# A change to a kernel

A Trainium2 kernel in raw Bass. Each change is traced through the code before it is run; then its result is given, and at the end why.

## The kernel

This version passes the check below. Parts that the changes do not touch are left out, as marked.

~~~python
from contextlib import ExitStack
import concourse.bass as bass
from concourse import mybir
F32 = mybir.dt.float32
BF16 = mybir.dt.bfloat16
ALU = mybir.AluOpType
ACT = mybir.ActivationFunctionType
P = 128
B, T, D = 4, 1024, 128
TAPS = 4
DI, S = 256, 16
NB = DI // P
HALF = 512
NH = T // HALF
CH = 128
NCH = T // CH
CT = B * CH
E0, F0, SH = 16, 64, 352
SB = -(-SH // P)
U0 = E0 * F0 // P + SB
PE_ = 20
L, E1, F1 = 4, 4, 512
FB = F1 // P
EPS = 1e-5
NEVER = -3.0e38
def program(nc, A, out):
    dram = lambda n: A[n]
    with ExitStack() as top:
        def sbuf(name, shape, dt=F32, ctx=top):
            return ctx.enter_context(nc.sbuf_tensor(name, shape, dt))
        def psum(name, shape, dt=F32, ctx=top):
            return ctx.enter_context(nc.psum_tensor(name, shape, dt))
        def sem(name):
            return top.enter_context(nc.semaphore(name))
        X = sbuf("X", [P, B, TAPS - 1 + T])
# ... lines 36 to 40 left out
def mamba(nc, A, ctx, X, ident, sem):
    def sbuf(name, shape, dt=F32):
        return ctx.enter_context(nc.sbuf_tensor(name, shape, dt))
    PAD = TAPS - 1
# ... lines 45 to 79 left out
    acc_y = ctx.enter_context(nc.psum_tensor("acc_y", [P, NB, NH, HALF], F32))
    acc_b = ctx.enter_context(nc.psum_tensor("acc_b", [P, NH, HALF], F32))
    acc_c = ctx.enter_context(nc.psum_tensor("acc_c", [P, NH, HALF], F32))
# ... lines 83 to 115 left out
    NS = NB * S
    with nc.Block() as block:
# ... lines 118 to 158 left out
            def conv(b):
                for h in range(NH):
                    mm = nc.tensor.matmul(acc_c[:, h, :], w_in[:, P:2 * P],
                                          X[:, bass.ds(b, 1), PAD + h * HALF:PAD + (h + 1) * HALF],
                                          start=True, stop=True)
                mm.then_inc(in_done, 1)
                for h in range(NH):
                    for k in range(TAPS):
                        mm = nc.tensor.matmul(acc_b[:, h, :], w_tap[:, k, :],
                                              X[:, bass.ds(b, 1), k + h * HALF:k + (h + 1) * HALF],
                                              start=(k == 0), stop=(k == TAPS - 1))
                mm.then_inc(conv_done, 1)
            def project(b):
                def z(j, acc):
                    for h in range(NH):
                        mm = nc.tensor.matmul(acc[:, h, :], w_in[:, DI + j * P:DI + (j + 1) * P],
                                              X[:, bass.ds(b, 1), PAD + h * HALF:PAD + (h + 1) * HALF],
                                              start=True, stop=True)
                    mm.then_inc(z_done, 1)
# ... lines 178 to 195 left out
                def b_rows(s_, first):
                    if not first:
                        pe.wait_ge(b_copied, b * (S + 2) + s_ + 1)
                    for h in range(NH):
                        mm = nc.tensor.matmul(acc_b[:, h, :], pick[:, bass.ds(s_, 1), :],
                                              parts[:, h * HALF:(h + 1) * HALF], start=True, stop=True)
                    mm.then_inc(b_done, 1)
                def c_rows(s_):
                    pe.wait_ge(weighed_done, b * NS + s_ * 2 + 2)
                    for h in range(NH):
                        mm = nc.tensor.matmul(acc_c[:, h, :], pick[:, bass.ds(s_ + S, 1), :],
                                              parts[:, h * HALF:(h + 1) * HALF], start=True, stop=True)
                    mm.then_inc(c_done, 1)
# ... lines 209 to 232 left out
            def leave(b):
                for h in range(NH):
                    for j in range(NB):
                        mm = nc.tensor.matmul(acc_y[:, 0, h, :], w_out[:, j, :], du[:, j, h * HALF:(h + 1) * HALF],
                                              start=(j == 0), stop=(j == NB - 1))
                    mm.then_inc(out_done, 1)
# ... lines 239 to 252 left out
        def _(act):
            act.wait_ge(loaded, 13 * 16)
            nc.scalar.activation(a_exp[:, :, :], a_log[:, :, :], ACT.Exp).then_inc(a_exp_done, 1)
            with act.Fori(0, B) as b:
# ... lines 257 to 275 left out
                def b_copy(s_, slot, first):
                    act.wait_ge(b_done, b * (S + 2) + s_ + 1)
                    if not first:
                        act.wait_ge(drive_done, b * NS + s_ * 2 + 1)
                    nc.scalar.copy(b_row[:, slot, :], acc_b[:, :, :].rearrange("p h t -> p (h t)")).then_inc(b_copied, 1)
                b_copy(0, 0, True)
                act.preload_act_table(ACT.Exp)
# ... lines 283 to 294 left out
        def _(dve):
# ... lines 296 to 301 left out
            for j in range(NB):
                nc.vector.tensor_scalar(d_diag[:, j, :], ident[:, :], d_par[:, j:j + 1], None, ALU.mult).then_inc(prep, 1)
            dve.sem_inc(scan_done, 2 * NB)
            dve.sem_inc(drive_done, 3)
            dve.sem_inc(b_copied, 1)
            dve.sem_inc(weighed_done, 2)
            dve.sem_inc(summed, 2)
            dve.sem_inc(x_added, 1)
            def conv(b):
                v = acc_c[:, :, :].rearrange("p h t -> p (h t)")
                dve.wait_ge(in_done, b + 1)
                nc.vector.tensor_scalar(conv1[:, :], v, conv_w1[:, TAPS - 1:TAPS], None, ALU.mult).then_inc(taps_done, 1)
                for lag in range(1, TAPS):
                    dve.wait_ge(taps_done, b * TAPS + lag)
                    nc.vector.scalar_tensor_tensor(out=conv1[:, lag:], in0=v[:, 0:T - lag],
                                                   scalar=conv_w1[:, TAPS - 1 - lag:TAPS - lag], in1=conv1[:, lag:],
                                                   op0=ALU.mult, op1=ALU.add).then_inc(taps_done, 1)
            def project(b):
                dve.wait_ge(ssm_done, b + 1)
# ... lines 321 to 330 left out
                for j, acc in ((0, acc_y[:, 1, :, :]), (1, acc_b[:, :, :])):
                    dve.wait_ge(soft_abs, b * NB + (j + 1))
                    nc.vector.tensor_scalar(delta[:, j, :], acc.rearrange("p h t -> p (h t)"), b_dt[:, j:j + 1], 0.0,
                                            ALU.add, ALU.max).then_inc(dt_taken, 1)
                    dve.wait_ge(soft_exp, b * NB + (j + 1))
                    nc.vector.tensor_scalar(t_abs[:, j, :], t_exp[:, j, :], 1.0, None, ALU.add).then_inc(soft_inc, 1)
                    dve.wait_ge(soft_inc, b * NB + (j + 1))
                    nc.vector.scalar_tensor_tensor(out=t_abs[:, j, :], in0=t_abs[:, j, :], scalar=-1.0, in1=t_exp[:, j, :],
                                                   op0=ALU.add, op1=ALU.subtract).then_inc(soft_step, 1)
            def scan(b):
                for j in range(NB):
                    dve.wait_ge(soft_fixed, b * NB + (j + 1))
                    dve.wait_ge(soft_ln, b * NB + (j + 1))
                    nc.vector.tensor_tensor(delta[:, j, :], delta[:, j, :], t_ln[:, j, :], ALU.add).then_inc(delta_done, 1)
                    dve.wait_ge(delta_done, b * NB + (j + 1))
                    nc.vector.tensor_tensor(du[:, j, :], delta[:, j, :], xd[:, j, :], ALU.mult).then_inc(du_done, 1)
                with dve.Fori(0, S // 2) as sp_:
                    for k in range(2):
                        for j in range(NB):
# ... lines 350 to 353 left out
                            nc.vector.tensor_tensor_scan(state[:, j, :], decay[:, NB * k + j, :], drive[:, NB * k + j, :], 0.0,
                                                         ALU.mult, ALU.add).then_inc(scan_done, 1)
                        for j in range(NB):
                            n = b * NS + sp_ * 4 + (2 * k + j)
# ... lines 358 to 368 left out
            def leave(b):
                for h in range(NH):
                    x_h = X[:, bass.ds(b, 1), PAD + h * HALF:PAD + (h + 1) * HALF].rearrange("p o t -> p (o t)")
                    dve.wait_ge(out_done, b * NH + (h + 1))
                    nc.vector.tensor_tensor(x_h, x_h, acc_y[:, 0, h, :], ALU.add).then_inc(x_added, 1)
            conv(0)
            project(0)
# ... lines 376 to 382 left out
def after_mamba(nc, A, ctx, X, ident, sem, out):
    def sbuf(name, shape, dt=F32):
        return ctx.enter_context(nc.sbuf_tensor(name, shape, dt))
    def psum(name, shape, dt=F32):
        return ctx.enter_context(nc.psum_tensor(name, shape, dt))
    ones = sbuf("ones", [P, P])
    scratch = sbuf("scratch", [P, 1])
    mean_w = sbuf("mean_w", [P, P])
    minus_half = sbuf("minus_half", [P, B])
    w_router0 = sbuf("w_router0", [P, E0])
# ... lines 393 to 408 left out
    crest0 = sbuf("crest0", [P, B, E0])
    combT0 = sbuf("combT0", [96, CT], BF16)
    share = sbuf("share", [P, CT])
    res0 = sbuf("res0", [P, CT])
    mid_x = sbuf("mid_x", [P, CT])
    x2 = sbuf("x2", [P, CT])
    xtok = sbuf("xtok", [P, NCH, B, D])
    silu = sbuf("silu", [P, CT])
    hid0 = sbuf("hid0", [P, CT])
    hid0w = sbuf("hid0w", [P, 2, CT])
    w_ih = sbuf("w_ih", [P, P])
    w_hh = sbuf("w_hh", [PE_ + 2, P])
    hist = sbuf("hist", [PE_ + 2, B, CH + 1])
    hprev = sbuf("hprev", [PE_ + 2, B, CH])
    gate_t = sbuf("gate_t", [P, B])
    cand = sbuf("cand", [32, B])
    keep = sbuf("keep", [64, B])
    add_c = sbuf("add_c", [64, B])
    cell = sbuf("cell", [64, B])
    cell_t = sbuf("cell_t", [96, B])
    w_mu = sbuf("w_mu", [PE_ + 2, 4])
    w_mub = sbuf("w_mub", [PE_ + 2, 4, P])
    steps = sbuf("steps", [P, 2, T])
    icol = sbuf("icol", [P, NCH])
    causal = sbuf("causal", [P, (2 * NCH - 1) * CH], BF16)
    mw = sbuf("mw", [P, 2, CT])
    mdrive = sbuf("mdrive", [P, CT])
    mu = sbuf("mu", [P, B, CH + 1])
    esig = sbuf("esig", [P, CT])
    at_a = sbuf("at_a", [P, CT])
    at_b = sbuf("at_b", [P, CT])
    xl = sbuf("xl", [P, 2, CT])
    xhat = sbuf("xhat", [P, CT])
    comb_b = sbuf("comb_b", [P, E1, CT])
    hid1 = sbuf("hid1", [P, 2, CT])
    weighted = sbuf("weighted", [P, 2, CT])
    at_z, at_q, at_w, at_m, at_s = weighted, xhat, hid1, comb_b, xl
    ss = sbuf("ss", [P, B])
    rnorm = sbuf("rnorm", [P, B])
    rtok = sbuf("rtok", [P, B, D])
    stats = sbuf("stats", [P, B, 6])
    mv = sbuf("mv", [P, B, 2])
    vtok = sbuf("vtok", [P, B])
    rstd_t = sbuf("rstd_t", [P, B])
    ntok = sbuf("ntok", [P, B, D])
    w1 = sbuf("w1", [P, L * E1, F1])
    w2 = sbuf("w2", [P, L * E1 * FB, D])
    w_router1 = sbuf("w_router1", [P, L * E1])
    b_router1 = sbuf("b_router1", [P, L, B, E1])
    ln_g = sbuf("ln_g", [P, L * E1])
    ln_b = sbuf("ln_b", [P, L * E1])
    b1 = sbuf("b1", [P, L * E1 * FB])
    b1f = sbuf("b1f", [P, L * E1 * FB])
    b2 = sbuf("b2", [P, L * E1])
    pick1 = sbuf("pick1", [96, E1, P], BF16)
    logit1 = sbuf("logit1", [P, B, 16])
    left1 = sbuf("left1", [P, B, 16])
    top1 = sbuf("top1", [P, B, 8])
    mid1 = sbuf("mid1", [P, B, 1])
    arg1 = sbuf("arg1", [P, B, E1])
    tanh1 = sbuf("tanh1", [P, B, E1])
    half1 = sbuf("half1", [P, B, E1])
    mask1 = sbuf("mask1", [P, B, E1])
    comb1 = sbuf("comb1", [P, B, E1])
    comb3_1 = sbuf("comb3_1", [P, B, 96], BF16)
    crest1 = sbuf("crest1", [P, B, E1])
    combT1 = sbuf("combT1", [96, CT], BF16)
    x3 = sbuf("x3", [P, CT])
    result = sbuf("result", [P, CT])
    p_gates = psum("p_gates", [P, B, CH])
    p_hid = psum("p_hid", [P, 2, CT])
    p_acc1 = psum("p_acc1", [P, CT])
    p_misc1 = psum("p_misc1", [P, CT])
    p_gate = psum("p_gate", [P, CT])
    p_up = psum("p_up", [P, CT])
    p_acc0 = psum("p_acc0", [P, CT])
    class Norm:
        def __init__(self, name, misc, small, centred, square):
            self.misc, self.small = misc, small
            self.centred, self.square = centred, square
            self.var = sbuf(name + "_var", [P, B])
            self.rstd = sbuf(name + "_rstd", [P, B])
            self.src_ready = sem(name + "_src_ready")
            self.mean_done = sem(name + "_mean_done")
            self.centred_done = sem(name + "_centred_done")
            self.square_done = sem(name + "_square_done")
# ... lines 495 to 499 left out
    n0 = Norm("n0", p_gate, p_up, hid0, silu)
    n1 = Norm("n1", p_misc1, p_acc1, mdrive, esig)
    loaded = sem("r_loaded")
    loaded_w = sem("r_loaded_w")
# ... lines 504 to 549 left out
    sq_done = sem("a_sq_done")
    ss_summed = sem("a_ss_summed")
    ss_done = sem("a_ss_done")
    rn_done = sem("a_rn_done")
    rt_done = sem("a_rt_done")
    st_done = sem("a_st_done")
    mv_done = sem("a_mv_done")
    vt_done = sem("a_vt_done")
    rs_done = sem("a_rs_done")
    nt_done = sem("a_nt_done")
    x3t_done = sem("a_x3t_done")
    g_logit = sem("f1_logit")
    g_arg = sem("f1_arg")
    g_tanh = sem("f1_tanh")
    g_step = sem("f1_step")
    g_comb = sem("f1_comb")
    g_combT = sem("f1_combT")
    g_combT_taken = sem("f1_combT_taken")
    g_rows = sem("f1_rows")
    g_rows_taken = sem("f1_rows_taken")
    g_h = sem("f1_h")
    g_gelu = sem("f1_gelu")
    g_weighted = sem("f1_weighted")
    g_summed = sem("f1_summed")
    g_y = sem("f1_y")
    g_x = sem("f1_x")
    NL = L + 1
    UN = E1 * FB
    tile = lambda t, j: t[:, j * P:(j + 1) * P]
    flat = lambda t: t.rearrange("p b t -> p (b t)")
    def norm_pe(nm, n, src, extra=None):
        pe = nc.tensor
        pe.wait_ge(nm.src_ready, n + 1)
        nc.tensor.matmul(nm.misc[:, :], mean_w[:, :], src, start=True, stop=True).then_inc(nm.mean_done, 1)
        if extra is not None:
            extra()
        yield
        yield
        pe.wait_ge(nm.square_done, n + 1)
        for j in range(B):
            mm = nc.tensor.matmul(nm.small[:, 448 + j:449 + j], tile(nm.square, j), mean_w[:, 0:1],
                                  start=True, stop=True)
        mm.then_inc(nm.var_done, 1)
        yield
        yield
        pe.wait_ge(nm.rstd_done, n + 1)
        for j in range(B):
            mm = nc.tensor.matmul(tile(nm.misc, j), nm.rstd[:, j:j + 1].to_broadcast([P, P]), ident[:, :],
                                  start=True, stop=True)
        mm.then_inc(nm.rstd_rows, 1)
        yield
    def norm_act(nm, n):
        yield
        nc.scalar.wait_ge(nm.centred_done, n + 1)
        nc.scalar.activation(nm.square[:, :], nm.centred[:, :], ACT.Square).then_inc(nm.square_done, 1)
        yield
        yield
        yield
        yield
    def norm_dve(nm, n, src, dst):
        dve = nc.vector
        dve.wait_ge(nm.mean_done, n + 1)
        nc.vector.tensor_tensor(nm.centred[:, :], src, nm.misc[:, :], ALU.subtract).then_inc(nm.centred_done, 1)
        yield
        yield
        dve.wait_ge(nm.var_done, n + 1)
        nc.vector.tensor_scalar(nm.var[:, :], nm.small[:, 448:448 + B], EPS, None, ALU.add).then_inc(nm.var_taken, 1)
        yield
        yield
        dve.wait_ge(nm.rstd_rows, n + 1)
        dve.wait_ge(nm.centred_done, n + 1)
        nc.vector.tensor_tensor(dst, nm.centred[:, :], nm.misc[:, :], ALU.mult).then_inc(nm.out_done, 1)
        yield
    def norm_pool(nm, n):
        yield
        yield
        nc.gpsimd.wait_ge(nm.var_taken, n + 1)
        nc.gpsimd.tensor_tensor(nm.rstd[:, :], nm.var[:, :], minus_half[:, :], ALU.pow).then_inc(nm.rstd_done, 1)
        yield
        yield
        yield
    def choose_dve(n, E, W, bank, bias, logit, left, top, mid, arg, half, mask, comb, tanh_, comb3, crest, s_logit, s_step, s_arg, s_tanh, s_comb):
        dve = nc.vector
        dve.wait_ge(s_logit, n + 1)
        found = bank[:, 0:B * E].rearrange("p (b e) -> p b e", b=B)
        if bias is None:
            nc.vector.tensor_copy(logit[:, :, 0:E], found).then_inc(s_step, 1)
        else:
            nc.vector.tensor_tensor(logit[:, :, 0:E], found, bias, ALU.add).then_inc(s_step, 1)
        dve.wait_ge(s_step, n * 9 + 1)
        nc.vector.memset(scratch[:, :], 0.0)
        for j in range(B):
# ... lines 642 to 644 left out
        dve.wait_ge(s_step, n * 9 + 2)
        nc.vector.tensor_tensor(mid[:, :, :], top[:, :, 0:1], top[:, :, 1:2], ALU.add).then_inc(s_step, 1)
        dve.wait_ge(s_step, n * 9 + 3)
        nc.vector.scalar_tensor_tensor(out=arg[:, :, :], in0=mid[:, :, :].to_broadcast([P, B, E]), scalar=-0.5,
                                       in1=logit[:, :, 0:E], op0=ALU.mult, op1=ALU.add).then_inc(s_arg, 1)
        nc.vector.memset(top[:, :, 2:8], -NEVER).then_inc(s_step, 1)
        dve.wait_ge(s_step, n * 9 + 4)
# ... lines 652 to 657 left out
        dve.wait_ge(s_tanh, n + 1)
        nc.vector.tensor_scalar(half[:, :, :], tanh_[:, :, :], 0.5, 0.5, ALU.mult, ALU.add)
        dve.wait_ge(s_step, n * 9 + 5)
        nc.vector.tensor_tensor(mask[:, :, :], left[:, :, 0:E], logit[:, :, 0:E], ALU.not_equal).then_inc(s_step, 1)
# ... lines 662 to 671 left out
    def choose_act(n, arg, tanh_, s_arg, s_tanh):
        nc.scalar.wait_ge(s_arg, n + 1)
        nc.scalar.activation(tanh_[:, :, :], arg[:, :, :], ACT.Tanh).then_inc(s_tanh, 1)
    def layer0_pe(q):
# ... lines 676 to 679 left out
        yield
        yield from norm_pe(n0, 2 * q, res0[:, :])
        if isinstance(q, int) and q == 0:
            pe.wait_ge(loaded, 15 * 16)
        pe.wait_ge(n0.out_done, 2 * q + 1)
        for j in range(B):
            mm = nc.tensor.matmul(p_up[:, j * E0:(j + 1) * E0], tile(mid_x, j), w_router0[:, :], start=True, stop=True)
        mm.then_inc(logit_done, 1)
        yield
        nc.tensor.matmul(p_gate[:, :], w_share[:, :].to_broadcast([P, P]), mid_x[:, :], start=True, stop=True)\
            .then_inc(share_done, 1)
        for _ in range(3):
# ... lines 692 to 699 left out
        for u in range(U0):
            n = q * U0 + u
            if u:
                pe.wait_ge(hidw_done, n)
            nc.tensor.matmul(p_gate[:, :], w_gate[:, u, :], mid_x[:, :], start=True, stop=True).then_inc(gate_done, 1)
            yield
            nc.tensor.matmul(p_up[:, :], w_up[:, u, :], mid_x[:, :], start=True, stop=True).then_inc(up_done, 1)
            yield
            if u < E0 // 2:
                pe.wait_ge(act0_done, n + 1)
                nc.tensor.matmul(p_gate[:, :], pair[:, u, :], combT0[:, :], start=True, stop=True)\
                    .then_inc(rows_done, 1)
            if u:
                nc.tensor.matmul(p_acc0[:, :], w_down[:, u - 1, :], hid0w[:, (u - 1) % 2, :],
                                 start=(u == 1), stop=False).then_inc(down_done, 1)
            yield
        pe.wait_ge(hidw_done, (q + 1) * U0)
        nc.tensor.matmul(p_acc0[:, :], w_down[:, U0 - 1, :], hid0w[:, (U0 - 1) % 2, :],
                         start=False, stop=True).then_inc(down_done, 1)
        yield
        yield from norm_pe(n0, 2 * q + 1, res0[:, :])
        pe.wait_ge(n0.out_done, 2 * q + 2)
        for j in range(B):
            mm = nc.tensor.transpose(p_up[:, j * P:(j + 1) * P], tile(x2, j), ident[:, :])
        mm.then_inc(xt_done, 1)
    def layer0_act(q):
        act = nc.scalar
        yield
        yield from norm_act(n0, 2 * q)
        yield
        act.wait_ge(share_done, q + 1)
# ... lines 731 to 735 left out
        act.wait_ge(combT_done, q + 1)
        nc.scalar.copy(combT0[:, :], p_up[0:96, :].bitcast(BF16)[:, 0:CT]).then_inc(combT_taken, 1)
        yield
        for u in range(U0):
# ... lines 740 to 744 left out
        yield
        yield from norm_act(n0, 2 * q + 1)
        act.wait_ge(xt_done, q + 1)
        if not isinstance(q, int) or q > 1:
            act.wait_ge(ss_done, q - 1)
        nc.scalar.copy(xtok[:, bass.ds(q, 1), :, :].rearrange("p o b d -> p (o b d)"), p_up[:, :]).then_inc(xt_ready, 1)
    def layer0_dve(q):
        dve = nc.vector
        nc.vector.tensor_copy(res0[:, :].rearrange("p (b t) -> p b t", b=B), X[:, :, bass.ds(q * CH + (TAPS - 1), CH)])\
            .then_inc(n0.src_ready, 1)
        yield
        yield from norm_dve(n0, 2 * q, res0[:, :], mid_x[:, :])
        yield from choose_dve(q, E0, E0, p_up, None, logit0, left0, top0, mid0, arg0, half0, mask0, comb0, tanh0, comb3_0, crest0,
                              logit_done, r_step, arg_done, tanh_done, comb_done)
        yield
        dve.wait_ge(share_tanh, q + 1)
        nc.vector.tensor_scalar(share[:, :], share[:, :], 0.25, 0.25, ALU.mult, ALU.add).then_inc(share_ready, 1)
        yield
        for u in range(U0):
# ... lines 764 to 768 left out
            nc.vector.scalar_tensor_tensor(out=hid0[:, :], in0=silu[:, :], scalar=1.0, in1=p_gate[:, :],
                                           op0=ALU.add, op1=ALU.mult).then_inc(act0_done, 1)
            dve.wait_ge(act0_done, n + 1)
            dve.wait_ge(up_done, n + 1)
# ... lines 773 to 777 left out
            if u < E0 // 2:
                dve.wait_ge(rows_done, q * (E0 // 2) + u + 1)
                weight = p_gate[:, :]
            else:
                dve.wait_ge(share_ready, q + 1)
                weight = share[:, :]
# ... lines 784 to 786 left out
        if not isinstance(q, int) or q:
            dve.wait_ge(in_gates, q)
        nc.vector.tensor_tensor(res0[:, :], mid_x[:, :], p_acc0[:, :], ALU.add).then_inc(n0.src_ready, 1)
        yield
        yield from norm_dve(n0, 2 * q + 1, res0[:, :], x2[:, :])
    ATT, LAYER = 25, UN + 7
    FOLD = 19 + 3 * U0
    def layer1_pe(q):
        pe = nc.tensor
        pe.wait_ge(h_saved, q + 1)
        if not isinstance(q, int) or q:
            pe.wait_ge(n1.out_done, q * NL)
        for g in range(4):
            if g >= 2:
                pe.wait_ge(mup_taken, q * 4 + (g - 1))
            nc.tensor.matmul(p_hid[:, g % 2, :], w_mub[:, g, :], hprev[:, :, :], start=True, stop=True).then_inc(mup_done, 1)
            yield
        for _ in range(6):
            yield
        pe.wait_ge(xt_ready, q + 1)
        pe.wait_ge(esig_done, q + 1)
        for i in range(NCH):
            pe.wait_ge(wm_done, q * NCH + i + 1)
            for j in range(B):
                mm = nc.tensor.matmul(tile(p_acc1, j), tile(at_m[:, i % 2, :], j), xtok[:, i, j, :],
                                 start=(i == 0 and j == 0), stop=False, skip_group_check=True)
            mm.then_inc(ctx_part, 1)
            yield
        pe.wait_ge(ws_done, (q + 1) * NCH)
        for j in range(B):
            mm = nc.tensor.matmul(p_misc1[:, j:j + 1], tile(at_s[:, 1, :], j), ones[:, 0:1], start=True, stop=True)
        mm.then_inc(ss_summed, 1)
        for _ in range(6):
            yield
        pe.wait_ge(nt_done, q + 1)
        for j in range(B):
            mm = nc.tensor.transpose(tile(p_misc1, j), ntok[:, j, :], ident[:, :])
        mm.then_inc(x3t_done, 1)
        yield
        for l in range(L):
            n = q * L + l
            src = x3[:, :] if l == 0 else xl[:, l % 2, :]
            def logits():
                for j in range(B):
                    mm = nc.tensor.matmul(p_hid[:, 0, j * E1:(j + 1) * E1], tile(src, j),
                                          w_router1[:, l * E1:(l + 1) * E1], start=True, stop=True)
                mm.then_inc(g_logit, 1)
            ln = norm_pe(n1, q * NL + l, src, logits)
            for s_ in range(5):
                next(ln)
                if s_ == 4:
                    pe.wait_ge(g_comb, 2 * n + 2)
                    for j in range(B):
                        mm = nc.tensor.transpose(p_hid[0:96, 1, :].bitcast(BF16)[:, j * P:(j + 1) * P],
                                                 comb3_1[:, j, :], ident_b[:, :])
                    mm.then_inc(g_combT, 1)
                yield
            pe.wait_ge(n1.out_done, q * NL + l + 1)
            for v in range(UN + 2):
                if v < E1:
                    if v == 0:
                        pe.wait_ge(g_combT_taken, n + 1)
                    else:
                        pe.wait_ge(g_rows_taken, n * E1 + v)
                    nc.tensor.matmul(p_misc1[:, :], pick1[:, v, :], combT1[:, :], start=True, stop=True)\
                        .then_inc(g_rows, 1)
                if v < UN:
                    if v >= 2:
                        pe.wait_ge(g_gelu, n * UN + v - 1)
                    nc.tensor.matmul(p_hid[:, v % 2, :], w1[:, l * E1 + v // FB, (v % FB) * P:(v % FB + 1) * P], xhat[:, :],
                                     start=True, stop=True).then_inc(g_h, 1)
                if v >= 2:
                    w = v - 2
                    e, f = w // FB, w % FB
                    pe.wait_ge(g_gelu, n * UN + w + 1)
                    if f == 0 and e == 1:
                        pe.wait_ge(g_rows_taken, (n + 1) * E1)
                    if f == 0 and e >= 2:
                        pe.wait_ge(g_weighted, n * E1 + e - 1)
                    nc.tensor.matmul((p_acc1, p_misc1)[e % 2][:, :], w2[:, (l * E1) * FB + w, :], hid1[:, w % 2, :],
                                     start=(f == 0), stop=(f == FB - 1)).then_inc(g_y, 1)
                yield
        yield from norm_pe(n1, q * NL + L, xl[:, L % 2, :])
    def layer1_act(q):
        act = nc.scalar
        for _ in range(3):
            yield
        act.wait_ge(mup_done, q * 4 + 4)
        nc.scalar.activation(esig[:, :], p_hid[:, 1, :], ACT.Exp, scale=-1.0).then_inc(esig_done, 1)
        for _ in range(4):
            yield
        for i in range(NCH):
            act.wait_ge(z_done, q * NCH + i + 1)
            if i:
                act.wait_ge(w_done, q * NCH + i)
            nc.scalar.activation(at_q[:, :], at_z[:, i % 2, :], ACT.Square).then_inc(q_done, 1)
            if i >= 2:
                act.wait_ge(wm_done, q * NCH + i - 1)
            act.wait_ge(q_done, q * NCH + i + 1)
            nc.scalar.activation(at_w[:, i % 2, :], at_q[:, :], ACT.Exp, scale=-1.0).then_inc(w_done, 1)
            yield
        for _ in range(9):
            yield
        act.wait_ge(x3t_done, q + 1)
        nc.scalar.copy(x3[:, :], p_misc1[:, :]).then_inc(n1.src_ready, 1)
        yield
        for l in range(L):
            n = q * L + l
            ln = norm_act(n1, q * NL + l)
            for s_ in range(5):
                next(ln)
                if s_ == 2:
                    choose_act(n, arg1, tanh1, g_arg, g_tanh)
                if s_ == 4:
                    act.wait_ge(g_combT, n + 1)
                    nc.scalar.copy(combT1[:, :], p_hid[0:96, 1, :].bitcast(BF16)[:, 0:CT]).then_inc(g_combT_taken, 1)
                yield
            for v in range(UN + 2):
                if v < E1:
                    act.wait_ge(g_rows, n * E1 + v + 1)
                    nc.scalar.copy(comb_b[:, v, :], p_misc1[:, :]).then_inc(g_rows_taken, 1)
                if v < UN:
                    act.wait_ge(g_h, n * UN + v + 1)
                    if v >= 2:
                        act.wait_ge(g_y, n * UN + v - 1)
                    nc.scalar.activation(hid1[:, v % 2, :], p_hid[:, v % 2, :], ACT.Gelu,
                                         bias=b1f[:, l * UN + v:l * UN + v + 1]).then_inc(g_gelu, 1)
                yield
        yield from norm_act(n1, q * NL + L)
    def layer1_dve(q):
        dve = nc.vector
        dve.wait_ge(mup_done, q * 4 + 1)
        nc.vector.tensor_scalar(mw[:, 0, :], p_hid[:, 0, :], 0.0, None, ALU.max).then_inc(mup_taken, 1)
        yield
        dve.wait_ge(mup_done, q * 4 + 2)
        nc.vector.tensor_scalar(mw[:, 1, :], p_hid[:, 1, :], 0.0, 1.0 / T, ALU.max, ALU.mult).then_inc(mup_taken, 1)
        yield
        dve.wait_ge(mup_done, q * 4 + 3)
        nc.vector.scalar_tensor_tensor(out=mdrive[:, :].rearrange("p (b t) -> p b t", b=B),
                                       in0=p_hid[:, 0, :].rearrange("p (b t) -> p b t", b=B), scalar=0.0,
                                       in1=steps[:, 0:1, bass.ds(q * CH, CH)].to_broadcast([P, B, CH]),
                                       op0=ALU.max, op1=ALU.mult).then_inc(mup_taken, 1)
        nc.vector.tensor_copy(mu[:, :, 0:1], mu[:, :, CH:CH + 1]).then_inc(mup_taken, 1)
        yield
        dve.wait_ge(mup_taken, q * 4 + 4)
        nc.vector.tensor_tensor(mdrive[:, :], mdrive[:, :], mw[:, 1, :], ALU.add).then_inc(m_step, 1)
        yield
        dve.wait_ge(m_step, q * 3 + 1)
        for j in range(B):
            mm = nc.vector.tensor_tensor_scan(mu[:, j, 1:CH + 1], tile(mw[:, 0, :], j), tile(mdrive, j), mu[:, j, 0:1],
                                              ALU.mult, ALU.add)
        mm.then_inc(mu_done, 1)
        dve.wait_ge(esig_done, q + 1)
        nc.vector.tensor_scalar(mw[:, 1, :], esig[:, :], 1.0, 0.5 ** 0.5, ALU.add, ALU.mult).then_inc(m_step, 1)
        yield
        dve.wait_ge(m_step, q * 3 + 2)
# ... lines 943 to 970 left out
        dve.wait_ge(ss_summed, q + 1)
        nc.vector.tensor_scalar(ss[:, :], p_misc1[:, 0:B], 1e-24, None, ALU.max).then_inc(ss_done, 1)
        yield
        yield
        dve.wait_ge(rn_done, q + 1)
        dve.wait_ge(xt_ready, q + 1)
        for j in range(B):
            mm = nc.vector.scalar_tensor_tensor(out=rtok[:, j, :], in0=tile(p_acc1, j), scalar=rnorm[:, j:j + 1],
                                                in1=xtok[:, bass.ds(q, 1), j, :].rearrange("p o d -> p (o d)"),
                                                op0=ALU.mult, op1=ALU.add)
        mm.then_inc(rt_done, 1)
        yield
        dve.wait_ge(rt_done, q + 1)
        for j in range(B):
            mm = nc.vector.bn_stats(stats[:, j, :], rtok[:, j, :])
        mm.then_inc(st_done, 1)
        dve.wait_ge(st_done, q + 1)
        nc.vector.memset(scratch[:, :], 0.0)
        for j in range(B):
            mm = nc.vector.bn_aggr(mv[:, j, :], stats[:, j, :])
        mm.then_inc(mv_done, 1)
        dve.wait_ge(mv_done, q + 1)
        nc.vector.tensor_scalar(vtok[:, :], mv[:, :, 1:2].rearrange("p b o -> p (b o)"), EPS, None, ALU.add).then_inc(vt_done, 1)
        yield
        yield
        dve.wait_ge(rs_done, q + 1)
        for j in range(B):
            mm = nc.vector.tensor_scalar(ntok[:, j, :], rtok[:, j, :], mv[:, j, 0:1], rstd_t[:, j:j + 1],
                                         ALU.subtract, ALU.mult)
        mm.then_inc(nt_done, 1)
        yield
        yield
        for l in range(L):
            n = q * L + l
            src = x3[:, :] if l == 0 else xl[:, l % 2, :]
            ln = norm_dve(n1, q * NL + l, src, xhat[:, :])
            ch = choose_dve(n, E1, 8, p_hid[:, 0, :], b_router1[:, l, :, :], logit1, left1, top1, mid1, arg1, half1, mask1, comb1, tanh1, comb3_1, crest1,
                            g_logit, g_step, g_arg, g_tanh, g_comb)
            for s_ in range(5):
                next(ln)
                next(ch, None)
                yield
            grown = xl[:, (l + 1) % 2, :]
            for v in range(UN + 2):
                e, f = v // FB - 1, v % FB
                if f == 1 and e >= 0:
                    m = n * E1 + e
                    dve.wait_ge(g_y, n * UN + (e + 1) * FB)
                    dve.wait_ge(g_rows_taken, m + 1)
                    nc.vector.scalar_tensor_tensor(out=weighted[:, e % 2, :], in0=(p_acc1, p_misc1)[e % 2][:, :],
                                                   scalar=b2[:, l * E1 + e:l * E1 + e + 1], in1=comb_b[:, e, :],
                                                   op0=ALU.add, op1=ALU.mult).then_inc(g_weighted, 1)
                    dve.wait_ge(g_weighted, m + 1)
                    if e:
                        dve.wait_ge(g_summed, m)
                    ins = nc.vector.tensor_tensor(grown, grown if e else src, weighted[:, e % 2, :], ALU.add).then_inc(g_summed, 1)
                    if e == E1 - 1:
                        dve.wait_ge(g_summed, m + 1)
                        dve.sem_inc(n1.src_ready, 1)
                if l == L - 1 and v == 2 * FB + 2:
                    dve.wait_ge(g_summed, n * E1 + 2)
                    nc.vector.tensor_tensor(grown, grown, x3[:, :], ALU.add).then_inc(g_x, 1)
                    dve.wait_ge(g_x, q + 1)
                yield
        if not isinstance(q, int) or q:
            dve.wait_ge(stored, q * 16)
        yield from norm_dve(n1, q * NL + L, xl[:, L % 2, :], result[:, :])
    def layer1_pool(q):
        pool = nc.gpsimd
        for _ in range(8):
            yield
        for i in range(NCH):
            pool.wait_ge(wm_done, q * NCH + i + 1)
            square, total = at_s[:, 0, :], at_s[:, 1, :]
            if i:
                pool.wait_ge(ws_done, q * NCH + i)
            nc.gpsimd.tensor_tensor(square if i else total, at_m[:, i % 2, :], at_m[:, i % 2, :],
                                    ALU.mult).then_inc(sq_done, 1)
            pool.wait_ge(sq_done, q * NCH + i + 1)
            if i:
                nc.gpsimd.tensor_tensor(total, total, square, ALU.add).then_inc(ws_done, 1)
            else:
                pool.sem_inc(ws_done, 1)
            yield
        yield
        yield
        pool.wait_ge(ss_done, q + 1)
        nc.gpsimd.tensor_tensor(rnorm[:, :], ss[:, :], minus_half[:, :], ALU.pow).then_inc(rn_done, 1)
        yield
        yield
        yield
        pool.wait_ge(vt_done, q + 1)
# ... lines 1063 to 1065 left out
        for l in range(L + 1):
            yield from norm_pool(n1, q * NL + l)
            for _ in range(LAYER - 5):
                yield
    def layer0_pool(q):
        yield
        yield from norm_pool(n0, 2 * q)
        for _ in range(6 + 3 * U0):
            yield
        yield from norm_pool(n0, 2 * q + 1)
    def lstm_pe(i):
        pe = nc.tensor
        pe.wait_ge(n0.out_done, 2 * i + 2)
        if not isinstance(i, int) or i:
            pe.wait_ge(h_carried, i + 2)
            pe.wait_ge(cand_done, i * CH)
            pe.wait_ge(act_done, i * CH)
        else:
            pe.wait_ge(h_carried, 2)
        nc.tensor.matmul(p_gates[:, :, :], w_ih[:, :], x2[:, :].rearrange("p (b t) -> p b t", b=B),
                         start=True, stop=False, skip_group_check=True).then_inc(in_gates, 1)
        for t in range(CH):
            if t:
                pe.wait_ge(h_done, i * CH + t)
            nc.tensor.matmul(p_gates[:, :, t:t + 1], w_hh[:, :], hist[:, :, t:t + 1],
                             start=False, stop=False, skip_group_check=True).then_inc(gates_done, 1)
            yield
    def lstm_act(i):
        act = nc.scalar
        for t in range(CH):
            n = i * CH + t
            act.wait_ge(gates_done, n + 1)
            nc.scalar.activation(gate_t[0:96, :], p_gates[0:96, :, t:t + 1].rearrange("p b o -> p (b o)"), ACT.Tanh,
                                 scale=0.5).then_inc(act_done, 1)
            nc.scalar.activation(cand[:, :], p_gates[96:128, :, t:t + 1].rearrange("p b o -> p (b o)"), ACT.Tanh)\
                .then_inc(cand_done, 1)
            act.wait_ge(cell_done, n + 1)
            nc.scalar.activation(cell_t[64:64 + PE_, :], cell[32:32 + PE_, :], ACT.Tanh, scale=0.5).then_inc(cell_tanh, 1)
            yield
    def lstm_dve(i):
        dve = nc.vector
        for t in range(CH):
            n = i * CH + t
            dve.wait_ge(act_done, n + 1)
            nc.vector.scalar_tensor_tensor(out=keep[32:32 + PE_, :], in0=gate_t[32:32 + PE_, :], scalar=1.0,
                                           in1=cell[32:32 + PE_, :], op0=ALU.add, op1=ALU.mult).then_inc(keep_done, 1)
            dve.wait_ge(cand_done, n + 1)
            nc.vector.scalar_tensor_tensor(out=add_c[32:32 + PE_, :], in0=gate_t[0:PE_, :], scalar=1.0,
                                           in1=cand[0:PE_, :], op0=ALU.add, op1=ALU.mult).then_inc(keep_done, 1)
            dve.wait_ge(keep_done, 2 * n + 2)
            nc.vector.scalar_tensor_tensor(out=cell[32:32 + PE_, :], in0=keep[32:32 + PE_, :], scalar=0.5,
                                           in1=add_c[32:32 + PE_, :], op0=ALU.mult, op1=ALU.add).then_inc(cell_done, 1)
            dve.wait_ge(cell_tanh, n + 1)
            nc.vector.scalar_tensor_tensor(out=hist[0:PE_, :, t + 1:t + 2], in0=gate_t[64:64 + PE_, :].rearrange("p (b o) -> p b o", o=1),
                                           scalar=1.0, in1=cell_t[64:64 + PE_, :].rearrange("p (b o) -> p b o", o=1),
                                           op0=ALU.add, op1=ALU.mult).then_inc(h_done, 1)
            yield
        dve.wait_ge(h_done, (i + 1) * CH)
# ... lines 1124 to 1127 left out
    def fold_pe():
        for _ in range(FOLD):
            yield
        nc.tensor.wait_ge(loaded_w, (8 + B) * 16)
        for k in range(L * UN):
            mm = nc.tensor.matmul(p_hid[:, 0, k:k + 1], w1[:, k // FB, (k % FB) * P:(k % FB + 1) * P],
                                  ln_b[:, k // FB:k // FB + 1], start=True, stop=True)
            if k == L * UN - 1:
                mm.then_inc(fold_done, 1)
            if k % 2:
                yield
    def fold_dve():
        dve = nc.vector
        for _ in range(FOLD):
            yield
        dve.wait_ge(loaded_w, (8 + B) * 16)
        for _ in range(L * UN // 2):
            yield
        dve.wait_ge(fold_done, 1)
        nc.vector.tensor_tensor(b1f[:, :], b1[:, :], p_hid[:, 0, 0:L * UN], ALU.add).then_inc(prep_v, 1)
        for k in range(L * E1):
            yield
            nc.vector.tensor_scalar(w1[:, k, :], w1[:, k, :], ln_g[:, k:k + 1], None, ALU.mult).then_inc(prep_v, 1)
    def weave(lstm, layer1, layer0, fold=None):
        slot = 0
        live = {"lstm": lstm, "layer1": layer1, "layer0": layer0, "fold": fold}
        live = {k: g for k, g in live.items() if g is not None}
        while live:
            for k in list(live):
                heavy = slot >= ATT and (slot - ATT) % LAYER >= 6 and (slot - ATT) % LAYER < LAYER - 1
                if k == "layer0" and layer1 is not None and heavy and slot < CH:
                    continue
                if next(live[k], live) is live:
                    del live[k]
            slot += 1
    with nc.Block() as block:
        @block.sync
        def _(sp):
# ... lines 1166 to 1171 left out
            sp.dma_start(steps[:, :, :].rearrange("p k t -> p (k t)"),
                         A["c_steps"].rearrange("(o k) t -> o (k t)", o=1).to_broadcast([P, 2 * T])).then_inc(loaded, 16)
            for dst, name in ((w1[:, :, :], "w1T"), (w2[:, :, :], "w2T"), (w_router1[:, :], "w_router1T"),
                              (ln_g[:, :], "ln_gT"), (ln_b[:, :], "ln_bT"),
                              (b1[:, :], "b1T"), (b2[:, :], "b2T"), (pick1[:, :, :], "c_pick1")):
# ... lines 1177 to 1180 left out
            def store(q):
                sp.wait_ge(n1.out_done, (q + 1) * NL)
                sp.dma_start(out[:, :, bass.ds(q * CH, CH)], result[:, :].rearrange("p (b t) -> p b t", b=B)).then_inc(stored, 16)
            with sp.Fori(0, NCH) as q:
# ... lines 1185 to 1187 left out
        def _(pool):
            nc.gpsimd.memset(mean_w[:, :], 1.0 / D).then_inc(prep_p, 1)
            nc.gpsimd.memset(ones[:, :], 1.0).then_inc(prep_p, 1)
            nc.gpsimd.memset(minus_half[:, :], -0.5).then_inc(prep_p, 1)
# ... lines 1192 to 1209 left out
        def _(pe):
            pe.wait_ge(prep_p, 11)
            weave(None, None, layer0_pe(0))
            pe.wait_ge(prep_v, 5)
            weave(lstm_pe(0), None, layer0_pe(1), fold_pe())
            pe.wait_ge(prep_v, 6 + L * E1)
            with pe.Fori(1, NCH - 1) as i:
                weave(lstm_pe(i), layer1_pe(i - 1), layer0_pe(i + 1))
            weave(lstm_pe(NCH - 1), layer1_pe(NCH - 2), None)
            weave(None, layer1_pe(NCH - 1), None)
        @block.scalar
        def _(act):
            act.wait_ge(prep_p, 11)
            weave(None, None, layer0_act(0))
            act.wait_ge(loaded, 15 * 16)
            weave(lstm_act(0), None, layer0_act(1))
            with act.Fori(1, NCH - 1) as i:
                weave(lstm_act(i), layer1_act(i - 1), layer0_act(i + 1))
            weave(lstm_act(NCH - 1), layer1_act(NCH - 2), None)
            weave(None, layer1_act(NCH - 1), None)
# ... lines 1230 to 1246 left out
def kernel(**a):
# ... lines 1248 to 1253 left out
    arrays = {
# ... lines 1255 to 1265 left out
        "c_pick3": np.tile(np.eye(2 * S, 2 * S + 1), (3, 1)).astype(_mybir.dt.np(BF16)),
# ... lines 1267 to 1315 left out
    A, ins = {}, {}
    for name, v in arrays.items():
        v = np.ascontiguousarray(v)
        ins["in_" + name] = v
        A[name] = nc.dram_tensor("in_" + name, v.shape, _mybir.dt.from_np(v.dtype), kind="ExternalInput").ap()
    out = nc.dram_tensor("out_xT", (P, B, T), F32, kind="ExternalOutput").ap()
# ... lines 1322 to 1325 left out
~~~

## The check

Each version is built for the chip and then run in the instruction-level simulator with its race detector on. The run must end, and the outputs must be finite and agree with the reference within bounds. A version can fail by a data race, a semaphore race, a deadlock, NaN or inf, wrong values, a read of memory that it has not written, or a refusal by the build. The simulator fills memory that was never written with NaN and refuses most reads of bytes that still belong to an earlier tile. The race detector takes semaphore waits and drains, with what follows from them, as order. Queue order serves between TensorE's matmuls and transposes, except in the row-tile case below; on another engine it does not order a compute instruction's write after an earlier compute instruction's read, whatever the distance. It also counts as data races, when nothing orders them, two engines on one PSUM bank and 32-partition quadrant, reads included; two matmuls from different row tiles of one tiling mode into one bank and quadrant; and two Pool instructions in which different Q7 cores both read or both write the same 16 partitions, the cores being counted from each operand's start partition. A wait on an engine's compute instruction covers its earlier compute instructions. Most reads of SBUF or PSUM bytes last written under another tensor's name are refused, padding included.

## Change 1, to the kernel above

~~~diff
--- before.py
+++ after.py
@@ -442,6 +442,7 @@
     comb_b = sbuf("comb_b", [P, E1, CT])
     hid1 = sbuf("hid1", [P, 2, CT])
     weighted = sbuf("weighted", [P, 2, CT])
+    part = sbuf("part", [P, CT])
     at_z, at_q, at_w, at_m, at_s = weighted, xhat, hid1, comb_b, xl
     ss = sbuf("ss", [P, B])
     rnorm = sbuf("rnorm", [P, B])
@@ -577,10 +578,14 @@
     UN = E1 * FB
     tile = lambda t, j: t[:, j * P:(j + 1) * P]
     flat = lambda t: t.rearrange("p b t -> p (b t)")
-    def norm_pe(nm, n, src, extra=None):
+    def norm_pe(nm, n, src, extra=None, early=None):
         pe = nc.tensor
-        pe.wait_ge(nm.src_ready, n + 1)
-        nc.tensor.matmul(nm.misc[:, :], mean_w[:, :], src, start=True, stop=True).then_inc(nm.mean_done, 1)
+        if early is None:
+            pe.wait_ge(nm.src_ready, n + 1)
+            nc.tensor.matmul(nm.misc[:, :], mean_w[:, :], src, start=True, stop=True).then_inc(nm.mean_done, 1)
+        else:
+            early()
+            pe.wait_ge(nm.src_ready, n + 1)
         if extra is not None:
             extra()
         yield
@@ -608,6 +613,7 @@
         yield
     def norm_dve(nm, n, src, dst):
         dve = nc.vector
+        dve.wait_ge(nm.src_ready, n + 1)
         dve.wait_ge(nm.mean_done, n + 1)
         nc.vector.tensor_tensor(nm.centred[:, :], src, nm.misc[:, :], ALU.subtract).then_inc(nm.centred_done, 1)
         yield
@@ -823,6 +829,12 @@
             mm = nc.tensor.transpose(tile(p_misc1, j), ntok[:, j, :], ident[:, :])
         mm.then_inc(x3t_done, 1)
         yield
+        def mean_of_two(n):
+            pe.wait_ge(g_summed, n * E1 - 1)
+            nc.tensor.matmul(p_misc1[:, :], mean_w[:, :], part[:, :], start=True, stop=False, skip_group_check=True)
+            pe.wait_ge(g_weighted, n * E1)
+            nc.tensor.matmul(p_misc1[:, :], mean_w[:, :], weighted[:, (E1 - 1) % 2, :], start=False, stop=True,
+                             skip_group_check=True).then_inc(n1.mean_done, 1)
         for l in range(L):
             n = q * L + l
             src = x3[:, :] if l == 0 else xl[:, l % 2, :]
@@ -831,7 +843,7 @@
                     mm = nc.tensor.matmul(p_hid[:, 0, j * E1:(j + 1) * E1], tile(src, j),
                                           w_router1[:, l * E1:(l + 1) * E1], start=True, stop=True)
                 mm.then_inc(g_logit, 1)
-            ln = norm_pe(n1, q * NL + l, src, logits)
+            ln = norm_pe(n1, q * NL + l, src, logits, (lambda: mean_of_two(n)) if l else None)
             for s_ in range(5):
                 next(ln)
                 if s_ == 4:
@@ -848,7 +860,7 @@
                         pe.wait_ge(g_combT_taken, n + 1)
                     else:
                         pe.wait_ge(g_rows_taken, n * E1 + v)
-                    nc.tensor.matmul(p_misc1[:, :], pick1[:, v, :], combT1[:, :], start=True, stop=True)\
+                    nc.tensor.matmul(p_acc1[:, :], pick1[:, v, :], combT1[:, :], start=True, stop=True)\
                         .then_inc(g_rows, 1)
                 if v < UN:
                     if v >= 2:
@@ -863,10 +875,10 @@
                         pe.wait_ge(g_rows_taken, (n + 1) * E1)
                     if f == 0 and e >= 2:
                         pe.wait_ge(g_weighted, n * E1 + e - 1)
-                    nc.tensor.matmul((p_acc1, p_misc1)[e % 2][:, :], w2[:, (l * E1) * FB + w, :], hid1[:, w % 2, :],
+                    nc.tensor.matmul((p_misc1, p_acc1)[e % 2][:, :], w2[:, (l * E1) * FB + w, :], hid1[:, w % 2, :],
                                      start=(f == 0), stop=(f == FB - 1)).then_inc(g_y, 1)
                 yield
-        yield from norm_pe(n1, q * NL + L, xl[:, L % 2, :])
+        yield from norm_pe(n1, q * NL + L, xl[:, L % 2, :], None, lambda: mean_of_two((q + 1) * L))
     def layer1_act(q):
         act = nc.scalar
         for _ in range(3):
@@ -904,7 +916,7 @@
             for v in range(UN + 2):
                 if v < E1:
                     act.wait_ge(g_rows, n * E1 + v + 1)
-                    nc.scalar.copy(comb_b[:, v, :], p_misc1[:, :]).then_inc(g_rows_taken, 1)
+                    nc.scalar.copy(comb_b[:, v, :], p_acc1[:, :]).then_inc(g_rows_taken, 1)
                 if v < UN:
                     act.wait_ge(g_h, n * UN + v + 1)
                     if v >= 2:
@@ -1010,26 +1022,26 @@
                 next(ln)
                 next(ch, None)
                 yield
-            grown = xl[:, (l + 1) % 2, :]
             for v in range(UN + 2):
                 e, f = v // FB - 1, v % FB
-                if f == 1 and e >= 0:
+                if e >= 0 and f == (1 if e == E1 - 1 else 2):
                     m = n * E1 + e
                     dve.wait_ge(g_y, n * UN + (e + 1) * FB)
                     dve.wait_ge(g_rows_taken, m + 1)
-                    nc.vector.scalar_tensor_tensor(out=weighted[:, e % 2, :], in0=(p_acc1, p_misc1)[e % 2][:, :],
+                    nc.vector.scalar_tensor_tensor(out=weighted[:, e % 2, :], in0=(p_misc1, p_acc1)[e % 2][:, :],
                                                    scalar=b2[:, l * E1 + e:l * E1 + e + 1], in1=comb_b[:, e, :],
                                                    op0=ALU.add, op1=ALU.mult).then_inc(g_weighted, 1)
                     dve.wait_ge(g_weighted, m + 1)
                     if e:
                         dve.wait_ge(g_summed, m)
-                    ins = nc.vector.tensor_tensor(grown, grown if e else src, weighted[:, e % 2, :], ALU.add).then_inc(g_summed, 1)
-                    if e == E1 - 1:
-                        dve.wait_ge(g_summed, m + 1)
-                        dve.sem_inc(n1.src_ready, 1)
-                if l == L - 1 and v == 2 * FB + 2:
+                    done = e == E1 - 1
+                    nc.vector.tensor_tensor(xl[:, (l + 1) % 2, :] if done else part[:, :], part[:, :] if e else src,
+                                            weighted[:, e % 2, :], ALU.add).then_inc(n1.src_ready if done else g_summed, 1)
+                    if done:
+                        dve.sem_inc(g_summed, 1)
+                if l == L - 1 and v == 2 * FB + 3:
                     dve.wait_ge(g_summed, n * E1 + 2)
-                    nc.vector.tensor_tensor(grown, grown, x3[:, :], ALU.add).then_inc(g_x, 1)
+                    nc.vector.tensor_tensor(part[:, :], part[:, :], x3[:, :], ALU.add).then_inc(g_x, 1)
                     dve.wait_ge(g_x, q + 1)
                 yield
         if not isinstance(q, int) or q:
~~~

### Trace

1. The diff by hunk.
   - `part` [P, CT] F32 is a new SBUF tensor of 2048 bytes per partition.
   - `norm_pe` gains `early`, which replaces the mean matmul and moves the `src_ready` wait after it.
   - `norm_dve` gains a `src_ready` wait (n0 and n1).
   - `mean_of_two` is new: two matmuls into `p_misc1`, waits on `g_summed` and `g_weighted`, one `mean_done`.
   - Layers l>=1 and the final norm use it.
   - Row matmuls and the ACT row copy move from `p_misc1` to `p_acc1`. Expert outputs swap: e even in `p_misc1`, e odd in `p_acc1`.
   - DVE sums into `part`. Only e=3 writes `xl`, on `n1.src_ready`, with `sem_inc(g_summed, 1)`. Trips move to f==2 for e<3, and the x3 add moves to v=11 on `part`.

2. Space. Printed tensors of `after_mamba`, norms included and `part` excluded, come to 170052 bytes. X adds 4*1027*4 = 16432. The sixteen unseen lines 393-408 seem to be three expert weights of 11*128*4 = 5632, `pair`, `w_share` and the small `*0` tensors, about 21650 by their uses. With the identities the sum is near 208900, and with `part` near 210950. The Trainium skill's SBUF page gives about 208 KiB usable. Padding of some twenty tiny tensors adds several hundred bytes. It appears to fit, by less than 2 KiB; the unseen sizes leave this a residual risk.

3. DVE trips, with FB=4, UN=16 and v = 0..17. e=0 runs at v=6, e=1 at v=10, e=2 at v=14, all with f==2. e=3 runs at v=17 with f==1. v=18 does not exist, which explains the exception. Each e occurs once.

4. Is `part` built correctly? e=0 writes `part = src + weighted[0]`, e=1 and e=2 add to it, and each waits `g_summed >= m` first. For l=3, v=11 waits `g_summed >= 4n+2`, adds `x3`, and waits `g_x`; e=2 at v=14 follows. e=3 gives `xl = part + weighted[1]`. The sum equals the old one. The first access to `part` is the write at e=0, layer 0, so nothing unwritten is read.

5. Counts of `g_summed`. Three adds and one `sem_inc` give 4 per layer. The `sem_inc` fires without waiting for the e=3 add. Does anyone take it as that add's completion? `mean_of_two(n)` waits 4n-1, which is the e=2 add of layer n-1; for n=1 it is 3. The `sem_inc` comes after DVE's wait for exactly 4n-1, so it cannot fill in for the e=2 increment. In the next layer e=1 waits 4n+1, met by the e=0 add. Every DVE reader of `xl` in `norm_dve` now waits `src_ready`, incremented on completion. The early count stands in for nothing.

6. Counts of `n1.src_ready`. ACT's x3 copy gives one, the e=3 adds give four: NL=5 per q. `norm_dve(n1, q*NL + l)` waits q*5+l+1, matching. DVE increments for l+1 come only after it has waited for l. ACT's next copy follows `x3t_done`, far later. For n0, `res0` writes give one per norm, 2q+1 and 2q+2; no deadlock, since those writes precede the wait on the same queue.

7. `mean_done`. Layer 0 uses the old branch, l>=1 and the final one `mean_of_two`: five per q. The lambda reads `n` at the call inside `next(ln)`, when `n` is still q*L+l. The final lambda passes (q+1)*L, hence waits 16q+15 and 16q+16; for q=0 these are layer 3's e=2 add and its e=3 product. The accumulated result is mean_w applied to part + weighted[1], the mean of `xl`.

8. Accumulation group. The first matmul has `start=True`, the second False, with no yield between them. The Trainium skill's PSUM page says the start clears the bank's written bits over the written quadrants and a following flagless matmul adds. No other matmul enters `p_misc1` between, so the sum holds.

9. Is `p_misc1` free when the first mean matmul writes? Its last reader is DVE's e=2 product, now there because even e sits in `p_misc1`. DVE waits `g_weighted` before the e=2 add that raises `g_summed` to 4n-1. DVE's e=3 product reads `p_acc1`, another bank. No bank meeting.

10. Are `part` and `weighted[:, 1, :]` overwritten while PE reads them? `part` is next written at e=0 of the next layer, `weighted` slot 1 at e=1. DVE has waited `mean_done` in `norm_dve` by then, and that increment covers the earlier matmul. `weighted` is also `at_z`; its writers are in left-out lines of layer1_dve. Any DVE write there follows the final norm's `mean_done` wait. The e=3 add only reads `part`.

11. Rows in `p_acc1`. At v=0 the bank's previous readers are the e=3 product of the last layer (PE waited `g_weighted >= 4n`) and the variance read at columns 448..451. PE waited `rstd_done`, which Pool gives after `var_taken`, and then `out_done`. For l=0 the `rtok` read precedes `nt_done`. Rows 1..3 each wait for the previous copy through `g_rows_taken`.

12. Expert outputs. v=2 writes e=0 into `p_misc1`; its former reader, the DVE multiply by rstd rows, is closed by `n1.out_done`. v=6 writes e=1 into `p_acc1` after `g_rows_taken >= 4(n+1)`, so ACT's last row read is done. v=10 writes e=2 after `g_weighted >= 4n+1`, v=14 writes e=3 after `4n+2`. The reader of each bank is finished each time.

13. Variance matmuls write `p_acc1` after `square_done`; the e=3 read ended before `mean_of_two` returned. ACT reads rows from `p_acc1` at v=0..3 while PE may fill e=0 in the other bank; DVE reads no `p_acc1` before v=10.

14. Progress. Does the later DVE slot stall PE in a cycle? PE v=10 needs DVE v=6, PE v=14 needs DVE v=10. DVE v=6 needs `g_y` 4, issued at PE v=5; v=17 needs 16, issued at PE v=17. `mean_of_two` follows PE v=17 and needs DVE v=14 and v=17. All dependencies point backwards in the weave.

15. `xl` and `weighted` reuse. Slot (l+1)%2 is written at e=3, after the layer l-1 logits and centring. `at_s` slot 1 was read before `ss_summed`, which DVE waited. `weighted` slot 0 at e=2 follows the e=0 add, waited in e=1; slot 1 at e=3 follows the e=1 add, waited in e=2. PE logits read `xl` after the `src_ready` wait that still precedes `extra()`.

16. Weighing. No fault appears. The riskiest new access is PE's read of `part` and `weighted[:, 1, :]` against DVE's next writes, closed by `dve.wait_ge(nm.mean_done, n + 1)`; the bank swap is closed by `g_weighted` and `g_rows_taken`. Remaining risk is the narrow space and left-out attention lines. The forecast is a pass.

Verdict before the run: it passes the check (chance of passing: 87 in 100).

### Result

The version passed the check. It also gave the right result on a Trainium2 chip.

## Why change 1 passed

A near version failed with a data race:

~~~text
PsumBankConflict: PSUM bank conflict (core 0): PE WRITE(p_misc1) and the earlier DVE READ(p_misc1) both use PSUM bank 4, partitions 0-31, and nothing orders them: the earlier instruction is DVE instruction #1338 and engine PE is only synchronized with DVE instructions through #1337.
[cut]
~~~

From that version to this one:

~~~diff
--- before.py
+++ after.py
@@ -614,4 +614,5 @@
     def norm_dve(nm, n, src, dst):
         dve = nc.vector
+        dve.wait_ge(nm.src_ready, n + 1)
         dve.wait_ge(nm.mean_done, n + 1)
         nc.vector.tensor_tensor(nm.centred[:, :], src, nm.misc[:, :], ALU.subtract).then_inc(nm.centred_done, 1)
@@ -860,5 +861,5 @@
                     else:
                         pe.wait_ge(g_rows_taken, n * E1 + v)
-                    nc.tensor.matmul(p_misc1[:, :], pick1[:, v, :], combT1[:, :], start=True, stop=True)\
+                    nc.tensor.matmul(p_acc1[:, :], pick1[:, v, :], combT1[:, :], start=True, stop=True)\
                         .then_inc(g_rows, 1)
                 if v < UN:
@@ -875,5 +876,5 @@
                     if f == 0 and e >= 2:
                         pe.wait_ge(g_weighted, n * E1 + e - 1)
-                    nc.tensor.matmul((p_acc1, p_misc1)[e % 2][:, :], w2[:, (l * E1) * FB + w, :], hid1[:, w % 2, :],
+                    nc.tensor.matmul((p_misc1, p_acc1)[e % 2][:, :], w2[:, (l * E1) * FB + w, :], hid1[:, w % 2, :],
                                      start=(f == 0), stop=(f == FB - 1)).then_inc(g_y, 1)
                 yield
@@ -916,5 +917,5 @@
                 if v < E1:
                     act.wait_ge(g_rows, n * E1 + v + 1)
-                    nc.scalar.copy(comb_b[:, v, :], p_misc1[:, :]).then_inc(g_rows_taken, 1)
+                    nc.scalar.copy(comb_b[:, v, :], p_acc1[:, :]).then_inc(g_rows_taken, 1)
                 if v < UN:
                     act.wait_ge(g_h, n * UN + v + 1)
@@ -1028,5 +1029,5 @@
                     dve.wait_ge(g_y, n * UN + (e + 1) * FB)
                     dve.wait_ge(g_rows_taken, m + 1)
-                    nc.vector.scalar_tensor_tensor(out=weighted[:, e % 2, :], in0=(p_acc1, p_misc1)[e % 2][:, :],
+                    nc.vector.scalar_tensor_tensor(out=weighted[:, e % 2, :], in0=(p_misc1, p_acc1)[e % 2][:, :],
                                                    scalar=b2[:, l * E1 + e:l * E1 + e + 1], in1=comb_b[:, e, :],
                                                    op0=ALU.add, op1=ALU.mult).then_inc(g_weighted, 1)
~~~

The risky place is the first matmul of `mean_of_two`. It writes `p_misc1` after `pe.wait_ge(g_summed, n * E1 - 1)`, which covers the DVE only through the e=2 add. The e=3 product may still be running. Here that product reads `(p_misc1, p_acc1)[e % 2]`, that is `p_acc1`. The last expert read of `p_misc1` is e=2's, which the DVE finishes before the add that PE waits for.

In the near version the selection was `(p_acc1, p_misc1)[e % 2]`, so e=3 read `p_misc1`. PE's `g_weighted` wait stands only before the second matmul. The message names PE WRITE(p_misc1) against DVE READ(p_misc1) #1338, with PE synchronized through #1337. #1338 fits the e=3 product. #1337 need not be the e=2 add: in the weave the LSTM's DVE work stands between v=14 and v=17, and its `hist` write comes just before the e=3 product in the same slot. PE has waited for that write through `h_done`, and it does not cover the product either. The swap needs the rows in `p_acc1` too: at v=2, e=0 starts in `p_misc1` while row matmuls run to v=3.

The deciding rule comes from the check and the message: two engines on one PSUM bank and quadrant must be ordered. The Trainium skill's PSUM page gives the same hazard as a hardware error. The near version's behaviour on a chip was not run.

The trace in hindsight. Step 9 decided it: the e=3 product reads `p_acc1`, while the early mean matmul writes `p_misc1`. Steps 11 and 12 close the rest of the bank swap, and step 10 closes the reuse of `part` and `weighted`.

Step 2 is false in "come to 170052 bytes": the printed tensors, norms included and `part` excluded, add up to 170260. With its own other terms that gives about 209110, and about 211160 with `part`, still under about 208 KiB. The step also rested on a guess for the left-out tensors; the accepted build settles that doubt about space.

Step 10 rested partly on left-out `at_z` writers in `layer1_dve`; the pass found no race there.

To carry over. When a matmul is moved ahead of its old wait, list the last reader of its PSUM bank on every other engine, and check that the new, earlier wait covers that read. If experts alternate between banks, check which bank the last expert uses.
